# A change to a kernel

A Trainium2 kernel in raw Bass. Each change is traced through the code before it is run; then its result is given, and at the end why.

## The inputs

From the reference program:

~~~python
kernel_name = 'mk_gnn_preln_d2_gnn_r64_8ac063'
~~~

The reference program's inputs, by name, type and shape:

~~~text
x: float32 [100000, 128]
src: int32 [25000]
dst: int32 [25000]
edge_attr_32: float32 [25000, 32]
edge_weight: float32 [25000]
L0_gnn_Wq: float32 [128, 128]
L0_gnn_Wk: float32 [128, 128]
L0_gnn_Wv: float32 [128, 128]
L0_gnn_We: float32 [8, 32]
L1_gnn_Wm: float32 [257, 128]
L1_gnn_bm: float32 [128]
L1_gnn_W1: float32 [256, 128]
L1_gnn_b1: float32 [128]
L1_gnn_W2: float32 [128, 128]
L1_gnn_b2: float32 [128]
~~~

## The kernel

This version passes the check below. Parts that the changes do not touch are left out, as marked.

~~~python
from contextlib import ExitStack
import numpy as np
import concourse.bass as bass
from concourse import mybir
F32 = mybir.dt.float32
BF16 = mybir.dt.bfloat16
I32 = mybir.dt.int32
U32 = mybir.dt.uint32
ALU = mybir.AluOpType
ACT = mybir.ActivationFunctionType
P = 128
D = 128
HEADS = 8
CH = D // HEADS
KA = 32
ET = 4
EC = ET * P
NT = 16
NCH = NT * P
DT = NT // ET
NL = NT + 2 * ET
ACT_TILES = 20
ROOT_STEPS = 3
ROOT_BITS = 0x5F3759DF
EPS = 1e-5
NEG = -3.0e38
NO_ROW = 1 << 20
class Step:
    def __init__(self, i, par, last, n_edges, n_nodes):
        self.i, self.par, self.last = i, par, last
        self.c = i * 2 + par
        self.edge0 = n_edges - EC if last else i * (2 * EC) + par * EC
        self.node0 = n_nodes - NCH if last else i * (2 * NCH) + par * NCH
    def edges(self):
        return bass.ds(self.edge0, EC)
    def nodes(self):
        return bass.ds(self.node0, NCH)
def gnn_two_layers(nc, x, src, dst, edge_attr, edge_weight, Wq, Wk, Wv, We, Wm, bm, W1, b1, W2, b2, out):
    N, E = x.shape[0], src.shape[0]
    STEPS = -(-E // EC)
    assert STEPS == -(-N // NCH) and STEPS % 2 == 1
    FULL = STEPS - 1
    LOOPS = (FULL - 2) // 2
    LOOPS_B = LOOPS - 1
    EPP = E // 125
    def step(c, k=0):
        if isinstance(c, Step):
            if isinstance(c.i, int):
                return step(c.c + k)
            p = c.par + k
            return Step(c.i + p // 2, p % 2, False, E, N)
        n = c + k
        return Step(n // 2, n % 2, n == FULL, E, N) if n <= FULL else None
    def run(eng, body, rounds=LOOPS):
        for c in range(2):
            body(step(c))
        with eng.Fori(1, rounds) as i:
            for par in range(2):
                body(Step(i, par, False, E, N))
        for c in range(2 * rounds, STEPS):
            body(step(c))
    with ExitStack() as ctx:
        def sb(name, shape, dt=F32):
            return ctx.enter_context(nc.sbuf_tensor(name, shape, dt))
        def sem(name):
            return ctx.enter_context(nc.semaphore(name))
        def sem2(name):
            return [sem(f"{name}_{p}") for p in range(2)]
        bank = [ctx.enter_context(nc.psum_tensor(f"bank{b}", [P, 512], F32)) for b in range(8)]
        T_ps, H_ps, O_ps, E0, E1, E2, E3, E4 = bank
        restart_row = nc.dram_tensor("restart_row", [E], F32).ap()
        last_edge = nc.dram_tensor("last_edge", [N, 1], I32).ap()
        xs_rows = nc.dram_tensor("xs_rows", [E, D], F32).ap()
        x1_rows = nc.dram_tensor("x1_rows", [E, D], F32).ap()
# ... lines 75 to 83 left out
        b2_rep = sb("b2_rep", [P, 512])
        b2_part = sb("b2_part", [P, 3, 512], BF16)
        b2_rest = sb("b2_rest", [P, 2, 512])
        b2_rows = sb("b2_rows", [P, 512], BF16)
# ... lines 88 to 105 left out
        xs = sb("xs", [P, 2, ET, D])
        xd = sb("xd", [P, 2, ET, D])
        xd_kept = sb("xd_kept", [P, 2, ET, D])
# ... lines 109 to 113 left out
        sums, diff, q4, sq, var, guess, root, root_t, root_u = (sb(n, [P, NL]) for n in (
            "sums", "diff", "q4", "sq", "var", "guess", "root", "root_t", "root_u"))
# ... lines 116 to 128 left out
        w_in, col_in, b2_in, ix_in, l_in, ew_in0 = (sem(n) for n in
                                                    ("w_in", "col_in", "b2_in", "ix_in", "l_in", "ew_in0"))
        consts_pool, consts_dve = sem("consts_pool"), sem("consts_dve")
        setup_ps, setup_sb = sem("setup_ps"), sem("setup_sb")
        b2_split = sem("b2_split")
# ... lines 134 to 139 left out
        xs_stored, x1_stored, out_stored = sem2("xs_stored"), sem2("x1_stored"), sem2("out_stored")
        table_put, table_read = sem2("table_put"), sem2("table_read")
        ys_loaded, yd_loaded, ew_loaded, restartB_loaded = (sem2(n) for n in
                                                            ("ys_loaded", "yd_loaded", "ew_loaded", "restartB_loaded"))
# ... lines 144 to 149 left out
        nodes_normed, edges_normed, edges_normed_act = sem("nodes_normed"), sem("edges_normed"), sem("edges_normed_act")
        xd_copied = sem("xd_copied")
        hsT_ps, hdT_ps, attrT_ps, q_ps, k_ps, v_ps, s_ps, acc_ps, den_ps = (sem(n) for n in
            ("hsT_ps", "hdT_ps", "attrT_ps", "q_ps", "k_ps", "v_ps", "s_ps", "acc_ps", "den_ps"))
        hsT_ok, hdT_ok, attrT_ok, q_ok, s_ok = (sem(n) for n in ("hsT_ok", "hdT_ok", "attrT_ok", "q_ok", "s_ok"))
        hT_ps, hid_ps, o_ps, hT_ok, hid_ok, out_ok = (sem(n) for n in
            ("hT_ps", "hid_ps", "o_ps", "hT_ok", "hid_ok", "out_ok"))
        qk_ok, max_ok, gap0_ok, gaps_ok, carried = (sem(n) for n in ("qk_ok", "max_ok", "gap0_ok", "gaps_ok", "carried"))
        exp_ok, den_ok, bv_ok, acc_ok, rden_ok, att_ok, x1_ok = (sem(n) for n in
            ("exp_ok", "den_ok", "bv_ok", "acc_ok", "rden_ok", "att_ok", "x1_ok"))
        phaseA_stored = sem("phaseA_stored")
        lnB, scalesB, normedB, ydB_kept = (sem(n) for n in ("lnB", "scalesB", "normedB", "ydB_kept"))
        ysT_ps, ydT_ps, m_ps, g_ps, r_ps = (sem(n) for n in ("ysT_ps", "ydT_ps", "m_ps", "g_ps", "r_ps"))
        ysT_ok, ydT_ok, msg_ok, top_ok, g_ok, row_ok = (sem(n) for n in
            ("ysT_ok", "ydT_ok", "msg_ok", "top_ok", "g_ok", "row_ok"))
        ixB_staged, endB_staged = sem("ixB_staged"), sem("endB_staged")
        attr_v = lambda s: edge_attr[s.edges(), :].rearrange("(p j) k -> p j k", j=ET)
# ... lines 167 to 171 left out
        def _(sp):
            def load_node_rows(s, half):
                t = slice(half * NT // 2, (half + 1) * NT // 2)
                sp.dma_start(x_in[:, s.par, t], nodes_v(x, s)[:, t]).then_inc(x_loaded[half][s.par], 16)
            def load_attr(s):
                sp.dma_start(attr[:, s.par], attr_v(s)).then_inc(attr_loaded[s.par], 16)
            def load_restart(s, done):
                sp.dma_start(restart[:, s.par], spread(restart_row, s)).then_inc(done[s.par], 16)
            full = FULL * EC
            for tile_, a in ((src_i, src), (dst_i, dst)):
                sp.dma_start(tile_[:, 0:FULL, :], a[0:full].rearrange("(c p j) -> p c j", p=P, j=ET)).then_inc(ix_in, 16)
                sp.dma_start(tile_[:, FULL, :], a[E - EC:E].rearrange("(p j) -> p j", j=ET)).then_inc(ix_in, 16)
            sp.dma_start(dst_l[:, :], dst.rearrange("(p j) -> p j", p=125)).then_inc(l_in, 16)
            sp.wait_ge(consts_pool, 1)
# ... lines 186 to 211 left out
            for c in range(2):
                load_restart(step(c), restart_loaded)
            def open_gate():
                sp.sem_inc(sp_gate, 1)
            def store_xs(s):
                if s.last:
                    sp.wait_ge(xs_stored[1 - s.par], 16 * s.i)
                sp.wait_ge(xs_got[s.par], 16 * ET * (s.i + 1))
                open_gate()
                sp.dma_start(rows_v(xs_rows, s), xs[:, s.par]).then_inc(xs_stored[s.par], 16)
            store_xs(step(0))
            store_xs(step(1))
            def phase_a(s):
                far = step(s, 2)
                if far:
# ... lines 227 to 229 left out
                    load_attr(far)
                    sp.wait_ge(gaps_ok, s.c + 1)
                    open_gate()
                    load_restart(far, restart_loaded)
                if far:
                    sp.wait_ge(out_ok, DT * s.c + 2)
                    open_gate()
                    load_node_rows(far, 0)
                if s.last:
                    sp.wait_ge(out_stored[1 - s.par], 16 * s.i)
                sp.wait_ge(out_ok, DT * (s.c + 1))
                open_gate()
                if far:
                    load_node_rows(far, 1)
                sp.dma_start(nodes_v(out, s), x_out[:, s.par]).then_inc(out_stored[s.par], 16)
                if s.last:
                    sp.wait_ge(x1_stored[1 - s.par], 16 * s.i)
                sp.wait_ge(x1_ok, s.c + 1)
                open_gate()
                sp.dma_start(rows_v(x1_rows, s), x1[:, s.par]).then_inc(x1_stored[s.par], 16)
            run(sp, phase_a)
            for p in range(2):
                uses = FULL // 2 + (1 - p)
                for stored in (xs_stored, x1_stored, out_stored):
                    sp.wait_ge(stored[p], 16 * uses)
            sp.sem_inc(phaseA_stored, 1)
            def load_ys(s):
                sp.dma_start(xs[:, s.par], rows_v(xs_rows, s)).then_inc(ys_loaded[s.par], 16)
            def load_yd(s):
                sp.dma_start(xd[:, s.par], rows_v(x1_rows, s)).then_inc(yd_loaded[s.par], 16)
            def load_ew(s):
                sp.dma_start(ew[:, s.par], spread(edge_weight, s)).then_inc(ew_loaded[s.par], 16)
            for c in range(2):
                load_ys(step(c))
                load_yd(step(c))
                load_ew(step(c))
                load_restart(step(c), restartB_loaded)
            sp.wait_ge(normedB, 1)
            load_ys(step(2))
            sp.wait_ge(ydB_kept, 1)
            load_yd(step(2))
            def phase_b(s):
                far, farther = step(s, 2), step(s, 3)
                if farther:
                    sp.wait_ge(normedB, s.c + 2)
                    open_gate()
                    load_ys(farther)
                    sp.wait_ge(ydB_kept, s.c + 2)
                    open_gate()
                    load_yd(farther)
                if far:
                    sp.wait_ge(msg_ok, s.c + 1)
                    open_gate()
                    load_ew(far)
                    sp.wait_ge(top_ok, s.c + 1)
                    open_gate()
                    load_restart(far, restartB_loaded)
            run(sp, phase_b, LOOPS_B)
            for p in range(2):
                uses = FULL // 2 + (1 - p)
                sp.wait_ge(out_put[p], 16 * ET * uses)
        @block.gpsimd
        def _(pool):
# ... lines 293 to 297 left out
            pool.iota(edge_i[:, 0:FULL, :], pattern=[[EC, FULL], [1, ET]], base=0, channel_multiplier=ET)
            pool.iota(edge_i[:, FULL, :], pattern=[[1, ET]], base=E - EC, channel_multiplier=ET).then_inc(consts_pool, 1)
            pool.wait_ge(consts_pool, 3)
            pool.affine_select(out=ident[:, :], in_=ident[:, :], compare_op=ALU.not_equal, fill=1.0,
# ... lines 302 to 306 left out
            pool.affine_select(out=blocks, in_=blocks, compare_op=ALU.is_ge, fill=0.0, base=CH - 1,
                               pattern=[[CH, HEADS], [0, CH]], channel_multiplier=-1).then_inc(consts_pool, 1)
            def open_gate():
                pool.sem_inc(gate, 1)
            def gather(s, first):
                pool.wait_ge(xs_got[s.par], 16 * ET * s.i)
                pool.wait_ge(xd_got[s.par], 16 * ET * s.i)
                open_gate()
                pool.tensor_copy(gather_ix[:, s.par, 0], src_i[:, bass.ds(s.c, 1), :].rearrange("p a j -> p (a j)"))
                pool.tensor_copy(gather_ix[:, s.par, 1],
                                 dst_i[:, bass.ds(s.c, 1), :].rearrange("p a j -> p (a j)")).then_inc(ix_staged, 1)
                pool.wait_ge(ix_staged, s.c + 1)
                if not first:
                    pool.wait_ge(edges_normed, s.c - 1)
                    pool.wait_ge(edges_normed_act, s.c - 1)
                    pool.wait_ge(xd_copied, s.c - 1)
                    pool.wait_ge(xs_stored[s.par], 16 * s.i)
                open_gate()
                for rows, which, got in ((xs, 0, xs_got), (xd, 1, xd_got)):
                    for j in range(ET):
                        pool.indirect_dma_start(
                            out=rows[:, s.par, j], out_offset=None, in_=x,
                            in_offset=bass.IndirectOffsetOnAxis(ap=gather_ix[:, s.par, which, j:j + 1].bitcast(U32), axis=0),
                        ).then_inc(got[s.par], 16)
            pool.wait_ge(ix_in, 7 * 16)
            gather(step(0), True)
            gather(step(1), True)
            gather(step(2), False)
            def table_columns(a, first, width):
                return a[:, bass.ds(first, width), :].rearrange("p a j -> p (a j)")
            def put_entries(k, uses, n, first, width):
                cols_ = width * ET
                pool.wait_ge(table_put[k], 16 * uses)
                open_gate()
                pool.tensor_copy(table_ix[:, k, 0, 0:cols_], table_columns(end_i, first, width))
                pool.tensor_copy(table_ix[:, k, 1, 0:cols_], table_columns(edge_i, first, width)).then_inc(table_staged, 1)
                pool.wait_ge(table_staged, n + 1)
                open_gate()
                for j in range(cols_):
                    pool.indirect_dma_start(
# ... lines 347 to 349 left out
                        bounds_check=N - 1, oob_is_err=False).then_inc(table_put[k], 16)
            def read_entries(k, uses, n, first, width):
                cols_ = width * ET
                pool.wait_ge(table_read[k], 16 * uses)
                open_gate()
                pool.tensor_copy(table_ix[:, k, 0, 0:cols_], table_columns(src_i, first, width)).then_inc(table_staged, 1)
                pool.wait_ge(table_staged, n + 1)
                open_gate()
                for j in range(cols_):
                    pool.indirect_dma_start(
                        out=table_got[:, k, j:j + 1], out_offset=None, in_=last_edge,
                        in_offset=bass.IndirectOffsetOnAxis(ap=table_ix[:, k, 0, j:j + 1].bitcast(U32), axis=0),
                    ).then_inc(table_read[k], 16)
            def keep_entries(k, uses, first, width):
                cols_ = width * ET
                pool.wait_ge(table_read[k], 16 * uses)
                open_gate()
                pool.tensor_copy(table_columns(found, first, width), table_got[:, k, 0:cols_]).then_inc(found_kept, 1)
            def phase_a(s, table_work):
                farther = step(s, 3)
                if farther:
                    gather(farther, False)
                table_work(s)
            HALF = LOOPS // 2 + 1
# ... lines 374 to 376 left out
            def put_work(s):
                put_entries(s.par, 2 * ET * s.i, s.c, s.c * 2, 2)
# ... lines 379 to 389 left out
            def keep_last(s):
                keep_entries(1 - s.par, 2 * ET * (s.i - HALF + s.par), (s.c - put_steps) * 2 - 2, 2)
            def read_work(s):
                if not (isinstance(s.i, int) and s.c == put_steps):
                    keep_last(s)
                read_entries(s.par, 2 * ET * (s.i - HALF), s.c + 1, (s.c - put_steps) * 2, 2)
# ... lines 396 to 428 left out
            def put_rows(s):
                pool.wait_ge(out_put[s.par], 16 * ET * s.i)
                open_gate()
                pool.tensor_copy(gather_ix[:, s.par, 1],
                                 end_i[:, bass.ds(s.c, 1), :].rearrange("p a j -> p (a j)")).then_inc(endB_staged, 1)
                pool.wait_ge(endB_staged, s.c + 1)
                pool.wait_ge(row_ok, s.c + 1)
                if s.last:
                    pool.wait_ge(out_put[1 - s.par], 16 * ET * s.i)
                open_gate()
                for j in range(ET):
                    pool.indirect_dma_start(
                        out=out, out_offset=bass.IndirectOffsetOnAxis(
                            ap=gather_ix[:, s.par, 1, j:j + 1].bitcast(U32), axis=0),
                        in_=x1[:, s.par, j], in_offset=None,
                        bounds_check=N - 1, oob_is_err=False).then_inc(out_put[s.par], 16)
            pool.wait_ge(phaseA_stored, 1)
            pool.wait_ge(found_kept, done)
            open_gate()
            for c in range(3):
                replace_rows(step(c))
            def phase_b(s):
                farther = step(s, 3)
                if farther:
                    replace_rows(farther)
                put_rows(s)
            run(pool, phase_b, LOOPS_B)
        @block.vector
        def _(dve):
            def row_of(s, t):
                return (x_in[:, s.par, t] if t < NT else xs[:, s.par, t - NT] if t < NT + ET
                        else xd[:, s.par, t - NT - ET])
# ... lines 461 to 465 left out
            dve.memset(top[:, :, :], 0.0)
            dve.memset(WeT[:, :, :], 0.0).then_inc(consts_dve, 1)
            dve.wait_ge(l_in, 3 * 16)
            dve.tensor_tensor(restart_l[:, :], dst_l[:, :], prev_l[:, :], ALU.not_equal).then_inc(ends_found, 1)
            dve.wait_ge(ends_found, 1)
            dve.tensor_scalar(restart_l[:, :], restart_l[:, :], NEG, None, ALU.mult).then_inc(restart_ready, 1)
            dve.wait_ge(ix_in, 7 * 16)
            dve.tensor_tensor(inner[:, :, :], dst_i[:, :, :], next_i[:, :, :], ALU.is_equal).then_inc(ends_ready, 1)
            dve.wait_ge(ends_ready, 1)
            dve.scalar_tensor_tensor(end_i[:, :, :], inner[:, :, :], float(NO_ROW), dst_i[:, :, :],
                                     ALU.mult, ALU.add).then_inc(ends_ready, 1)
            dve.wait_ge(b2_in, 16)
            for k in range(1, 4):
                dve.tensor_copy(b2_rep[:, k * D:(k + 1) * D], b2_rep[:, 0:D]).then_inc(b2_split, 1)
            dve.wait_ge(b2_split, 3)
            dve.tensor_copy(b2_part[:, 0], b2_rep[:, :]).then_inc(b2_split, 1)
            dve.wait_ge(b2_split, 4)
            dve.tensor_tensor(b2_rest[:, 0], b2_rep[:, :], b2_part[:, 0], ALU.subtract).then_inc(b2_split, 1)
            dve.wait_ge(b2_split, 5)
            dve.tensor_copy(b2_part[:, 1], b2_rest[:, 0]).then_inc(b2_split, 1)
            dve.wait_ge(b2_split, 6)
            dve.tensor_tensor(b2_rest[:, 1], b2_rest[:, 0], b2_part[:, 1], ALU.subtract).then_inc(b2_split, 1)
            dve.wait_ge(b2_split, 7)
            dve.tensor_copy(b2_part[:, 2], b2_rest[:, 1]).then_inc(b2_split, 1)
            dve.wait_ge(b2_split, 8)
            dve.wait_ge(consts_dve, 1)
            for k in range(3):
                dve.tensor_copy(b2_rows[32 * k:32 * k + 1, :], b2_part[32 * k:32 * k + 1, k]).then_inc(b2_split, 1)
            dve.wait_ge(setup_ps, 1)
            dve.tensor_scalar(WqT[:, :], E0[:, 0:P], 1.0 / np.sqrt(CH), None, ALU.mult)
            for k, w in enumerate((WkT, WvT, WdT)):
                dve.tensor_copy(w[:, :], E0[:, (k + 1) * P:(k + 2) * P])
            for j in range(ET):
                last = dve.tensor_copy(WeT[KA * j:KA * (j + 1), j], E1[KA * j:KA * (j + 1), 0:P])
            last.then_inc(setup_sb, 1)
            dve.wait_ge(setup_ps, 2)
            dve.tensor_tensor(Wh[:, :], E2[:, 0:P], W1a[:, :], ALU.add)
            dve.wait_ge(col_in, 3 * 16)
            dve.tensor_tensor(cols[:, 3:4], E3[:, 0:1], cols[:, 1:2], ALU.add).then_inc(setup_sb, 1)
            def norm_stats(row, tiles):
                for t in tiles:
                    ins = dve.bn_stats(stats[:, t], row(t))
                return ins
            ROOT0 = 4
            LAST = ROOT0 + 3 * ROOT_STEPS
            def scales(stage, mine, batch, p, a, b, free=()):
                w = slice(a, b)
                dve.wait_ge(mine, batch * LAST + stage + 1)
                if stage == 0:
                    m0, m1, v0, v1 = stats[:, w, 1], stats[:, w, 4], stats[:, w, 2], stats[:, w, 5]
                    dve.tensor_tensor(sums[:, w], m0, m1, ALU.add)
                    dve.tensor_tensor(diff[:, w], m0, m1, ALU.subtract)
                    ins = dve.tensor_tensor(q4[:, w], v0, v1, ALU.add)
                elif stage == 1:
                    dve.scalar_tensor_tensor(sq[:, w], diff[:, w], 0.25, diff[:, w], ALU.mult, ALU.mult)
                    ins = dve.tensor_scalar(q4[:, w], q4[:, w], 1.0 / D, EPS, ALU.mult, ALU.add)
                elif stage == 2:
                    ins = dve.tensor_tensor(var[:, w], q4[:, w], sq[:, w], ALU.add)
                elif stage == 3:
                    dve.tensor_scalar(guess[:, w].bitcast(I32), var[:, w].bitcast(I32), 1, None,
                                      ALU.logical_shift_right).then_inc(half_ok, 1)
                    dve.wait_ge(half_ok, batch + 1 + (STEPS + 1 if mine is lnB else 0))
                    ins = dve.tensor_scalar(root[:, w].bitcast(I32), guess[:, w].bitcast(I32), -1.0,
                                            float(ROOT_BITS), ALU.mult, ALU.add)
# ... lines 530 to 540 left out
                if stage < LAST - 1:
                    ins.then_inc(mine, 1)
                else:
                    ins.then_inc(root_ok, 1)
            def shifts(done, roots, p, a, b):
                w = slice(a, b)
                dve.wait_ge(root_ok, roots)
                dve.scalar_tensor_tensor(shift[:, p, w], sums[:, w], -0.5, rstd[:, p, w],
                                         ALU.mult, ALU.mult).then_inc(done, 1)
            def norm_rows(s, tiles, row):
                for t in tiles:
                    ins = dve.tensor_scalar(h[:, s.par, t], row(t), rstd[:, s.par, t:t + 1], shift[:, s.par, t:t + 1],
                                            ALU.mult, ALU.add)
                return ins
            edge_tiles = range(NT, NL)
            dve_tiles = range(ACT_TILES, NL)
            def edge_stats(s):
                dve.wait_ge(xs_got[s.par], 16 * ET * (s.i + 1))
                dve.wait_ge(xd_got[s.par], 16 * ET * (s.i + 1))
                return norm_stats(lambda t: row_of(s, t), edge_tiles)
            def node_stats(s, halves=range(2)):
                for half in halves:
                    dve.wait_ge(x_loaded[half][s.par], 16 * (s.i + 1))
                    ins = norm_stats(lambda t: row_of(s, t), range(half * NT // 2, (half + 1) * NT // 2))
                return ins
            def edge_rows(s):
                norm_rows(s, dve_tiles, lambda t: row_of(s, t)).then_inc(edges_normed, 1)
            def products(s):
                dve.wait_ge(k_ps, s.c + 1)
                dve.wait_ge(q_ok, s.c + 1)
                dve.wait_ge(s_ps, s.c)
                dve.tensor_tensor(qk[:, :], q_sb[:, :], E2[:, :], ALU.mult).then_inc(qk_ok, 1)
            edge_stats(step(0)).then_inc(ln, 1)
            for k in range(LAST):
                scales(k, ln, 0, 0, NT, NL)
            shifts(scales_ready, 1, 0, NT, NL)
            dve.wait_ge(scales_ready, 1)
            edge_rows(step(0))
            node_stats(step(0))
            edge_stats(step(1)).then_inc(ln, 1)
            for k in range(LAST):
                scales(k, ln, 1, 1, 0, NL)
            shifts(scales_ready, 2, 1, 0, NL)
            dve.wait_ge(scales_ready, 2)
            edge_rows(step(1))
            products(step(0))
            edge_stats(step(2))
            node_stats(step(1), [0])
            def add_rows(s, k):
                if k == 0:
                    dve.wait_ge(out_stored[s.par], 16 * s.i)
                dve.wait_ge(o_ps, DT * s.c + k + 1)
                dve.tensor_tensor(x_out[:, s.par, ET * k:ET * (k + 1)],
                                  O_ps[:, :].rearrange("p (j d) -> p j d", j=ET),
                                  x_in[:, s.par, ET * k:ET * (k + 1)], ALU.add).then_inc(out_ok, 1)
            SEAM = FULL * EC - (E - EC)
            def phase_a(s):
# ... lines 598 to 601 left out
                def scale(*stages):
                    for k in stages:
                        if nxt:
                            scales(k, ln, s.c + 2, s.par, *tiles, free=[(nodes_normed, DT * s.c), (edges_normed_act, s.c + 1)])
# ... lines 606 to 646 left out
                dve.tensor_tensor(heads, heads, rden[:, :, :].rearrange("p j g -> p (j g)").unsqueeze(2)
                                  .broadcast_to([P, ET * HEADS, CH]), ALU.mult).then_inc(att_ok, 1)
                scale(*range(10, LAST))
                if nxt:
                    shifts(scales_ready, s.c + 3, s.par, *tiles)
                dve.wait_ge(att_ok, s.c + 1)
                dve.wait_ge(xd_copied, s.c + 1)
                dve.wait_ge(x1_stored[s.par], 16 * s.i)
                dve.tensor_tensor(x1[:, s.par], E4[:, :].rearrange("p (j d) -> p j d", j=ET),
                                  xd_kept[:, s.par], ALU.add).then_inc(x1_ok, 1)
                if far:
                    dve.wait_ge(scales_ready, s.c + 3)
                    dve.wait_ge(hdT_ps, s.c + 1)
                    edge_rows(far)
                add_rows(s, 2)
                if farther:
                    edge_stats(farther)
                if far:
                    node_stats(far, [0])
                add_rows(s, 3)
            run(dve, phase_a)
            def stats_b(s):
                dve.wait_ge(ys_replaced[s.par], 16 * ET * (s.i + 1))
                dve.wait_ge(yd_loaded[s.par], 16 * (s.i + 1))
                norm_stats(lambda t: row_of(s, t), edge_tiles).then_inc(lnB, 1)
            A_BATCHES = STEPS + 1
# ... lines 673 to 677 left out
            def phase_b(s):
                far = step(s, 2)
                before = EC - 1 - SEAM if s.last else EC - 1
                def scale(*stages):
                    for k in stages:
                        if far:
                            scales(k, lnB, s.c + 2, s.par, NT, NL, [(normedB, s.c + 1)])
                dve.wait_ge(m_ps, s.c + 1)
                dve.wait_ge(ew_loaded[s.par], 16 * (s.i + 1))
                dve.scalar_tensor_tensor(msg[:, :], ew[:, s.par], cols[:, 2:3], E2[:, :],
                                         ALU.mult, ALU.add).then_inc(msg_ok, 1)
                dve.wait_ge(msg_ok, s.c + 1)
                dve.wait_ge(restartB_loaded[s.par], 16 * (s.i + 1))
                dve.wait_ge(g_ps, s.c)
                dve.tensor_tensor_scan(top[:, s.par], restart[:, s.par], msg[:, :], top[:, 1 - s.par, before:before + 1],
                                       ALU.add, ALU.max).then_inc(top_ok, 1)
                if far:
                    stats_b(far)
                scale(*range(LAST))
                if far:
                    shifts(scalesB, A_BATCHES + s.c + 3, s.par, NT, NL)
                dve.wait_ge(r_ps, s.c + 1)
                dve.wait_ge(out_put[s.par], 16 * ET * s.i)
                dve.wait_ge(ydB_kept, s.c + 1)
                dve.tensor_tensor(x1[:, s.par], E4[:, :].rearrange("p (j d) -> p j d", j=ET),
                                  xd_kept[:, s.par], ALU.add).then_inc(row_ok, 1)
            run(dve, phase_b, LOOPS_B)
        @block.scalar
        def _(act):
            def turned(dst_tile, src_bank, func=ACT.Relu):
                return act.activation(dst_tile.rearrange("f (p j) -> f j p", j=ET),
                                      src_bank[:, :].rearrange("f (j p) -> f j p", j=ET), func)
            def normalise(s, tiles, p):
                for t in tiles:
                    row = (x_in[:, s.par, t] if t < NT else xs[:, s.par, t - NT] if t < NT + ET
                           else xd[:, s.par, t - NT - ET])
                    ins = act.activation(h[:, s.par, t], row, ACT.Relu, bias=shift[:, p, t:t + 1],
                                         scale=rstd[:, p, t:t + 1])
                return ins
            def keep_xd(s):
                act.wait_ge(xd_got[s.par], 16 * ET * (s.i + 1))
                act.activation(xd_kept[:, s.par], xd[:, s.par], ACT.Copy).then_inc(xd_copied, 1)
            act_edges = range(NT, ACT_TILES)
            def edge_columns(s):
                act.wait_ge(hsT_ps, s.c + 1)
                if not (isinstance(s.i, int) and s.c == 0):
                    act.wait_ge(v_ps, s.c - 1)
                turned(hsT[:, s.par], E0).then_inc(hsT_ok, 1)
                act.wait_ge(hdT_ps, s.c + 1)
                act.wait_ge(q_ps, s.c)
                turned(hdT[:, 0], E1).then_inc(hdT_ok, 1)
                act.wait_ge(attrT_ps, s.c + 1)
                act.wait_ge(s_ps, s.c)
                act.activation(attrT[:, :], E2[:, 0:P], ACT.Copy).then_inc(attrT_ok, 1)
            def queries(s):
                act.wait_ge(q_ps, s.c + 1)
                act.wait_ge(qk_ok, s.c)
                act.activation(q_sb[:, :], E1[:, :], ACT.Copy).then_inc(q_ok, 1)
            def scores(s):
                act.wait_ge(s_ps, s.c + 1)
                act.wait_ge(gaps_ok, s.c)
                act.activation(s_sb[:, :], E0[:, :], ACT.Copy).then_inc(s_ok, 1)
            def part(s, k):
                normalise(s, range(ET * k, ET * (k + 1)), 1 - s.par).then_inc(nodes_normed, 1)
# ... lines 742 to 751 left out
            def phase_a(s):
                nxt, far = step(s, 1), step(s, 2)
                def evac_h(k):
                    n = DT * s.c + k
                    act.wait_ge(hT_ps, n + 1)
                    act.wait_ge(hid_ps, n - 1 if k else n)
                    act.activation(hT[:, k % 2], T_ps[:, :], ACT.Relu).then_inc(hT_ok, 1)
                def evac_hid(k):
                    n = DT * s.c + k
                    act.wait_ge(hid_ps, n + 1)
                    act.wait_ge(o_ps, n - 1 if k else n)
                    act.activation(hid[:, k % 2], H_ps[:, :], ACT.Relu, bias=cols[:, 1:2]).then_inc(hid_ok, 1)
                evac_h(0)
# ... lines 765 to 767 left out
                evac_hid(0)
                act.wait_ge(gaps_ok, s.c + 1)
                act.activation(ga[:, :], ga[:, :], ACT.Exp)
                act.activation(gb[:, :], gb[:, :], ACT.Exp).then_inc(exp_ok, 1)
# ... lines 772 to 778 left out
                evac_hid(2)
                evac_h(3)
                if nxt:
                    act.wait_ge(scales_ready, s.c + 3)
                    act.wait_ge(hT_ps, DT * s.c)
                    part(nxt, 0)
                    scores(nxt)
                evac_hid(3)
                if far:
                    act.wait_ge(hdT_ps, s.c + 1)
                    normalise(far, act_edges, s.par).then_inc(edges_normed_act, 1)
                    act.wait_ge(x1_ok, s.c + 1)
                    keep_xd(far)
            run(act, phase_a)
            def columns_b(s):
                act.wait_ge(ysT_ps, s.c + 1)
                act.wait_ge(m_ps, s.c)
                turned(hsT[:, 0], E0).then_inc(ysT_ok, 1)
                act.wait_ge(ydT_ps, s.c + 1)
                if not (isinstance(s.i, int) and s.c == 0):
                    act.wait_ge(g_ps, s.c - 1)
                turned(hdT[:, s.par], E1).then_inc(ydT_ok, 1)
            def keep_yd(s):
                act.wait_ge(yd_loaded[s.par], 16 * (s.i + 1))
                act.activation(xd_kept[:, s.par], xd[:, s.par], ACT.Copy).then_inc(ydB_kept, 1)
            keep_yd(step(0))
            for c in range(2):
                act.wait_ge(scalesB, c + 1)
                normalise(step(c), range(NT, NL), c).then_inc(normedB, 1)
            columns_b(step(0))
            def phase_b(s):
                nxt, far = step(s, 1), step(s, 2)
                if nxt:
                    columns_b(nxt)
                    act.wait_ge(row_ok, s.c)
                    keep_yd(nxt)
                act.wait_ge(g_ps, s.c + 1)
                act.wait_ge(r_ps, s.c)
                act.activation(hidB[:, :], E3[:, :], ACT.Relu, bias=cols[:, 3:4]).then_inc(g_ok, 1)
                if far:
                    act.wait_ge(scalesB, s.c + 3)
                    act.wait_ge(ydT_ps, s.c + 1)
                    normalise(far, range(NT, NL), s.par).then_inc(normedB, 1)
            run(act, phase_b, LOOPS_B)
        @block.tensor
        def _(pe):
# ... lines 825 to 828 left out
            pe.transpose(E1[:, 0:P], we_rows[:, :, :].rearrange("p j k -> p (j k)"), ident[:, :]).then_inc(setup_ps, 1)
            pe.wait_ge(setup_sb, 1)
            pe.wait_ge(col_in, 3 * 16)
            pe.matmul(E2[:, 0:P], WdT[:, :], W1b[:, :], start=True, stop=True)
            pe.matmul(E3[:, 0:1], W1b[:, :], cols[:, 0:1], start=True, stop=True).then_inc(setup_ps, 1)
            pe.wait_ge(setup_sb, 2)
            pe.wait_ge(b2_split, 11)
            def turn(bank_, s, first):
                for j in range(ET):
                    ins = pe.transpose(bank_[:, j * P:(j + 1) * P], h[:, s.par, first + j], ident[:, :])
                return ins
            def rows_out(bank_, hidden):
                pe.matmul(bank_[:, :], ones_bf[:, :], b2_rows[:, :], start=True, stop=False, skip_group_check=True)
                for j in range(ET):
                    ins = pe.matmul(bank_[:, j * P:(j + 1) * P], hidden(j), W2s[:, :],
                                    start=False, stop=True, skip_group_check=True)
                return ins
            def edge_columns(s):
                pe.wait_ge(edges_normed, s.c + 1)
                pe.wait_ge(edges_normed_act, s.c + 1)
                pe.wait_ge(s_ok, s.c)
                turn(E0, s, NT).then_inc(hsT_ps, 1)
                pe.wait_ge(q_ok, s.c)
                turn(E1, s, NT + ET).then_inc(hdT_ps, 1)
                pe.wait_ge(attr_loaded[s.par], 16 * (s.i + 1))
                pe.wait_ge(qk_ok, s.c)
                pe.transpose(E2[:, 0:P], attr[:, s.par].rearrange("p j k -> p (j k)"), ident[:, :]).then_inc(attrT_ps, 1)
            def queries_keys(s):
                pe.wait_ge(hdT_ok, s.c + 1)
                pe.matmul(E1[:, :], WqT[:, :], hdT[:, 0], start=True, stop=True).then_inc(q_ps, 1)
                pe.wait_ge(hsT_ok, s.c + 1)
                pe.wait_ge(attrT_ok, s.c + 1)
                pe.matmul(E2[:, :], WkT[:, :], hsT[:, s.par], start=True, stop=True).then_inc(k_ps, 1)
            def scores(s):
                pe.wait_ge(qk_ok, s.c + 1)
                pe.matmul(E0[:, :], head_sum[:, :], qk[:, :], start=True, stop=False, skip_group_check=True)
                for j in range(ET):
                    ins = pe.matmul(E0[:, j::ET], WeT[:, j], attrT[:, :], start=False, stop=True, skip_group_check=True)
                ins.then_inc(s_ps, 1)
# ... lines 868 to 870 left out
            def phase_a(s):
                nxt = step(s, 1)
                def turn_h(k):
                    pe.wait_ge(nodes_normed, DT * s.c + k + 1)
                    pe.wait_ge(hT_ok, DT * s.c + k)
                    turn(T_ps, s, ET * k).then_inc(hT_ps, 1)
                def hidden(k):
                    n = DT * s.c + k
                    pe.wait_ge(hT_ok, n + 1)
                    pe.wait_ge(hid_ok, n)
                    pe.matmul(H_ps[:, :], W1a[:, :], hT[:, k % 2], start=True, stop=True).then_inc(hid_ps, 1)
                def second(k):
                    n = DT * s.c + k
                    pe.wait_ge(hid_ok, n + 1)
                    pe.wait_ge(out_ok, n)
                    rows_out(O_ps, lambda j: hid[:, k % 2, j * P:(j + 1) * P]).then_inc(o_ps, 1)
                pe.wait_ge(x1_ok, s.c)
                pe.wait_ge(hsT_ok, s.c + 1)
                pe.matmul(E4[:, :], WvT[:, :], hsT[:, s.par], start=True, stop=True).then_inc(v_ps, 1)
# ... lines 890 to 902 left out
                for j in range(ET):
                    ins = pe.transpose(E3[:, j * P:(j + 1) * P], den[:, s.par, j::ET], ident[:, :])
                ins.then_inc(den_ps, 1)
                for j in range(ET):
                    ins = pe.transpose(E4[:, j * P:(j + 1) * P], acc[:, s.par, j::ET], ident[:, :])
                ins.then_inc(acc_ps, 1)
                turn_h(3)
                second(2)
                if nxt:
                    scores(nxt)
                hidden(3)
                second(3)
            run(pe, phase_a)
            pe.wait_ge(x1_ok, STEPS)
            def columns_b(s):
                pe.wait_ge(normedB, s.c + 1)
                pe.wait_ge(ysT_ok, s.c)
                turn(E0, s, NT).then_inc(ysT_ps, 1)
                pe.wait_ge(ydT_ok, s.c)
                turn(E1, s, NT + ET).then_inc(ydT_ps, 1)
            def messages(s):
                pe.wait_ge(ysT_ok, s.c + 1)
                pe.wait_ge(msg_ok, s.c)
                pe.matmul(E2[:, :], Ws[:, :], hsT[:, 0], start=True, stop=True).then_inc(m_ps, 1)
            columns_b(step(0))
            messages(step(0))
            def phase_b(s):
                nxt = step(s, 1)
                if nxt:
                    columns_b(nxt)
                pe.wait_ge(ydT_ok, s.c + 1)
                pe.wait_ge(g_ok, s.c)
                pe.matmul(E3[:, :], Wh[:, :], hdT[:, s.par], start=True, stop=False)
                if nxt:
                    messages(nxt)
                pe.wait_ge(top_ok, s.c + 1)
                pe.matmul(E3[:, :], W1b[:, :], top[:, s.par], start=False, stop=True).then_inc(g_ps, 1)
                pe.wait_ge(g_ok, s.c + 1)
                pe.wait_ge(row_ok, s.c)
                rows_out(E4, lambda j: hidB[:, j::ET]).then_inc(r_ps, 1)
            run(pe, phase_b, LOOPS_B)
_INS = ["x", "src", "dst", "edge_attr_32", "edge_weight", "L0_gnn_Wq", "L0_gnn_Wk", "L0_gnn_Wv", "L0_gnn_We",
        "L1_gnn_Wm", "L1_gnn_bm", "L1_gnn_W1", "L1_gnn_b1", "L1_gnn_W2", "L1_gnn_b2"]
def kernel(**inputs):
# ... lines 947 to 950 left out
    for name in _INS:
        a = np.ascontiguousarray(inputs[name])
        arrays[f"in_{name}"] = a
        args.append(nc.dram_tensor(f"in_{name}", a.shape, mybir.dt.from_np(a.dtype), kind="ExternalInput").ap())
    shape = inputs["x"].shape
    args.append(nc.dram_tensor("out_x", shape, F32, kind="ExternalOutput").ap())
# ... lines 957 to 959 left out
~~~

## The check

Each version is built for the chip and then run in the instruction-level simulator with its race detector on. The run must end, and the outputs must be finite and agree with the reference within bounds. A version can fail by a data race, a semaphore race, a deadlock, NaN or inf, wrong values, a read of memory that it has not written, or a refusal by the build. The simulator fills memory that was never written with NaN and refuses most reads of bytes that still belong to an earlier tile.

## Change 1, to the kernel above

~~~diff
--- before.py
+++ after.py
@@ -157,7 +157,7 @@
         qk_ok, max_ok, gap0_ok, gaps_ok, carried = (sem(n) for n in ("qk_ok", "max_ok", "gap0_ok", "gaps_ok", "carried"))
         exp_ok, den_ok, bv_ok, acc_ok, rden_ok, att_ok, x1_ok = (sem(n) for n in
             ("exp_ok", "den_ok", "bv_ok", "acc_ok", "rden_ok", "att_ok", "x1_ok"))
-        phaseA_stored = sem("phaseA_stored")
+        x1_all_stored, out_all_stored = sem("x1_all_stored"), sem("out_all_stored")
         lnB, scalesB, normedB, ydB_kept = (sem(n) for n in ("lnB", "scalesB", "normedB", "ydB_kept"))
         ysT_ps, ydT_ps, m_ps, g_ps, r_ps = (sem(n) for n in ("ysT_ps", "ydT_ps", "m_ps", "g_ps", "r_ps"))
         ysT_ok, ydT_ok, msg_ok, top_ok, g_ok, row_ok = (sem(n) for n in
@@ -236,38 +236,53 @@
                     open_gate()
                     load_node_rows(far, 0)
                 if s.last:
+                    first_loads()
+                    store_x1(s)
+                    sp.wait_ge(x1_stored[s.par], 16 * (s.i + 1))
+                    sp.wait_ge(x1_stored[1 - s.par], 16 * s.i)
+                    sp.sem_inc(x1_all_stored, 1)
                     sp.wait_ge(out_stored[1 - s.par], 16 * s.i)
                 sp.wait_ge(out_ok, DT * (s.c + 1))
                 open_gate()
                 if far:
                     load_node_rows(far, 1)
                 sp.dma_start(nodes_v(out, s), x_out[:, s.par]).then_inc(out_stored[s.par], 16)
+                if not s.last:
+                    store_x1(s)
+            def store_x1(s):
                 if s.last:
                     sp.wait_ge(x1_stored[1 - s.par], 16 * s.i)
                 sp.wait_ge(x1_ok, s.c + 1)
                 open_gate()
                 sp.dma_start(rows_v(x1_rows, s), x1[:, s.par]).then_inc(x1_stored[s.par], 16)
-            run(sp, phase_a)
-            for p in range(2):
-                uses = FULL // 2 + (1 - p)
-                for stored in (xs_stored, x1_stored, out_stored):
-                    sp.wait_ge(stored[p], 16 * uses)
-            sp.sem_inc(phaseA_stored, 1)
             def load_ys(s):
                 sp.dma_start(xs[:, s.par], rows_v(xs_rows, s)).then_inc(ys_loaded[s.par], 16)
             def load_yd(s):
                 sp.dma_start(xd[:, s.par], rows_v(x1_rows, s)).then_inc(yd_loaded[s.par], 16)
             def load_ew(s):
                 sp.dma_start(ew[:, s.par], spread(edge_weight, s)).then_inc(ew_loaded[s.par], 16)
-            for c in range(2):
-                load_ys(step(c))
-                load_yd(step(c))
-                load_ew(step(c))
-                load_restart(step(c), restartB_loaded)
+            def first_loads():
+                sp.wait_ge(edges_normed, STEPS)
+                sp.wait_ge(edges_normed_act, STEPS)
+                sp.wait_ge(xd_copied, STEPS)
+                for p in range(2):
+                    sp.wait_ge(xs_stored[p], 16 * (FULL // 2 + (1 - p)))
+                    sp.wait_ge(x1_stored[p], 16 * (FULL // 2 - 1))
+                for c in (1, 0):
+                    load_ys(step(c))
+                    load_yd(step(c))
+                    load_ew(step(c))
+                for c in (1, 0):
+                    sp.wait_ge(gaps_ok, STEPS - c)
+                    load_restart(step(c), restartB_loaded)
+            run(sp, phase_a)
             sp.wait_ge(normedB, 1)
             load_ys(step(2))
             sp.wait_ge(ydB_kept, 1)
             load_yd(step(2))
+            for p in range(2):
+                sp.wait_ge(out_stored[p], 16 * (FULL // 2 + (1 - p)))
+            sp.sem_inc(out_all_stored, 1)
             def phase_b(s):
                 far, farther = step(s, 2), step(s, 3)
                 if farther:
@@ -316,13 +331,15 @@
                 pool.tensor_copy(gather_ix[:, s.par, 1],
                                  dst_i[:, bass.ds(s.c, 1), :].rearrange("p a j -> p (a j)")).then_inc(ix_staged, 1)
                 pool.wait_ge(ix_staged, s.c + 1)
-                if not first:
-                    pool.wait_ge(edges_normed, s.c - 1)
-                    pool.wait_ge(edges_normed_act, s.c - 1)
-                    pool.wait_ge(xd_copied, s.c - 1)
-                    pool.wait_ge(xs_stored[s.par], 16 * s.i)
-                open_gate()
                 for rows, which, got in ((xs, 0, xs_got), (xd, 1, xd_got)):
+                    if not first:
+                        if rows is xs:
+                            pool.wait_ge(edges_normed_act, s.c - 1)
+                            pool.wait_ge(xs_stored[s.par], 16 * s.i)
+                        else:
+                            pool.wait_ge(edges_normed, s.c - 1)
+                            pool.wait_ge(xd_copied, s.c - 1)
+                    open_gate()
                     for j in range(ET):
                         pool.indirect_dma_start(
                             out=rows[:, s.par, j], out_offset=None, in_=x,
@@ -433,6 +450,8 @@
                                  end_i[:, bass.ds(s.c, 1), :].rearrange("p a j -> p (a j)")).then_inc(endB_staged, 1)
                 pool.wait_ge(endB_staged, s.c + 1)
                 pool.wait_ge(row_ok, s.c + 1)
+                if isinstance(s.i, int) and s.c == 0:
+                    pool.wait_ge(out_all_stored, 1)
                 if s.last:
                     pool.wait_ge(out_put[1 - s.par], 16 * ET * s.i)
                 open_gate()
@@ -442,7 +461,7 @@
                             ap=gather_ix[:, s.par, 1, j:j + 1].bitcast(U32), axis=0),
                         in_=x1[:, s.par, j], in_offset=None,
                         bounds_check=N - 1, oob_is_err=False).then_inc(out_put[s.par], 16)
-            pool.wait_ge(phaseA_stored, 1)
+            pool.wait_ge(x1_all_stored, 1)
             pool.wait_ge(found_kept, done)
             open_gate()
             for c in range(3):
@@ -474,23 +493,6 @@
             dve.wait_ge(ends_ready, 1)
             dve.scalar_tensor_tensor(end_i[:, :, :], inner[:, :, :], float(NO_ROW), dst_i[:, :, :],
                                      ALU.mult, ALU.add).then_inc(ends_ready, 1)
-            dve.wait_ge(b2_in, 16)
-            for k in range(1, 4):
-                dve.tensor_copy(b2_rep[:, k * D:(k + 1) * D], b2_rep[:, 0:D]).then_inc(b2_split, 1)
-            dve.wait_ge(b2_split, 3)
-            dve.tensor_copy(b2_part[:, 0], b2_rep[:, :]).then_inc(b2_split, 1)
-            dve.wait_ge(b2_split, 4)
-            dve.tensor_tensor(b2_rest[:, 0], b2_rep[:, :], b2_part[:, 0], ALU.subtract).then_inc(b2_split, 1)
-            dve.wait_ge(b2_split, 5)
-            dve.tensor_copy(b2_part[:, 1], b2_rest[:, 0]).then_inc(b2_split, 1)
-            dve.wait_ge(b2_split, 6)
-            dve.tensor_tensor(b2_rest[:, 1], b2_rest[:, 0], b2_part[:, 1], ALU.subtract).then_inc(b2_split, 1)
-            dve.wait_ge(b2_split, 7)
-            dve.tensor_copy(b2_part[:, 2], b2_rest[:, 1]).then_inc(b2_split, 1)
-            dve.wait_ge(b2_split, 8)
-            dve.wait_ge(consts_dve, 1)
-            for k in range(3):
-                dve.tensor_copy(b2_rows[32 * k:32 * k + 1, :], b2_part[32 * k:32 * k + 1, k]).then_inc(b2_split, 1)
             dve.wait_ge(setup_ps, 1)
             dve.tensor_scalar(WqT[:, :], E0[:, 0:P], 1.0 / np.sqrt(CH), None, ALU.mult)
             for k, w in enumerate((WkT, WvT, WdT)):
@@ -515,12 +517,11 @@
                     m0, m1, v0, v1 = stats[:, w, 1], stats[:, w, 4], stats[:, w, 2], stats[:, w, 5]
                     dve.tensor_tensor(sums[:, w], m0, m1, ALU.add)
                     dve.tensor_tensor(diff[:, w], m0, m1, ALU.subtract)
-                    ins = dve.tensor_tensor(q4[:, w], v0, v1, ALU.add)
+                    ins = dve.scalar_tensor_tensor(q4[:, w], v0, EPS * D, v1, ALU.add, ALU.add)
                 elif stage == 1:
-                    dve.scalar_tensor_tensor(sq[:, w], diff[:, w], 0.25, diff[:, w], ALU.mult, ALU.mult)
-                    ins = dve.tensor_scalar(q4[:, w], q4[:, w], 1.0 / D, EPS, ALU.mult, ALU.add)
+                    ins = dve.scalar_tensor_tensor(sq[:, w], diff[:, w], 0.25, diff[:, w], ALU.mult, ALU.mult)
                 elif stage == 2:
-                    ins = dve.tensor_tensor(var[:, w], q4[:, w], sq[:, w], ALU.add)
+                    ins = dve.scalar_tensor_tensor(var[:, w], q4[:, w], 1.0 / D, sq[:, w], ALU.mult, ALU.add)
                 elif stage == 3:
                     dve.tensor_scalar(guess[:, w].bitcast(I32), var[:, w].bitcast(I32), 1, None,
                                       ALU.logical_shift_right).then_inc(half_ok, 1)
@@ -576,6 +577,23 @@
             shifts(scales_ready, 1, 0, NT, NL)
             dve.wait_ge(scales_ready, 1)
             edge_rows(step(0))
+            dve.wait_ge(b2_in, 16)
+            for k in range(1, 4):
+                dve.tensor_copy(b2_rep[:, k * D:(k + 1) * D], b2_rep[:, 0:D]).then_inc(b2_split, 1)
+            dve.wait_ge(b2_split, 3)
+            dve.tensor_copy(b2_part[:, 0], b2_rep[:, :]).then_inc(b2_split, 1)
+            dve.wait_ge(b2_split, 4)
+            dve.tensor_tensor(b2_rest[:, 0], b2_rep[:, :], b2_part[:, 0], ALU.subtract).then_inc(b2_split, 1)
+            dve.wait_ge(b2_split, 5)
+            dve.tensor_copy(b2_part[:, 1], b2_rest[:, 0]).then_inc(b2_split, 1)
+            dve.wait_ge(b2_split, 6)
+            dve.tensor_tensor(b2_rest[:, 1], b2_rest[:, 0], b2_part[:, 1], ALU.subtract).then_inc(b2_split, 1)
+            dve.wait_ge(b2_split, 7)
+            dve.tensor_copy(b2_part[:, 2], b2_rest[:, 1]).then_inc(b2_split, 1)
+            dve.wait_ge(b2_split, 8)
+            dve.wait_ge(consts_dve, 1)
+            for k in range(3):
+                dve.tensor_copy(b2_rows[32 * k:32 * k + 1, :], b2_part[32 * k:32 * k + 1, k]).then_inc(b2_split, 1)
             node_stats(step(0))
             edge_stats(step(1)).then_inc(ln, 1)
             for k in range(LAST):
@@ -661,9 +679,9 @@
                 add_rows(s, 2)
                 if farther:
                     edge_stats(farther)
+                add_rows(s, 3)
                 if far:
                     node_stats(far, [0])
-                add_rows(s, 3)
             run(dve, phase_a)
             def stats_b(s):
                 dve.wait_ge(ys_replaced[s.par], 16 * ET * (s.i + 1))
@@ -782,8 +800,9 @@
                     act.wait_ge(scales_ready, s.c + 3)
                     act.wait_ge(hT_ps, DT * s.c)
                     part(nxt, 0)
+                evac_hid(3)
+                if nxt:
                     scores(nxt)
-                evac_hid(3)
                 if far:
                     act.wait_ge(hdT_ps, s.c + 1)
                     normalise(far, act_edges, s.par).then_inc(edges_normed_act, 1)
@@ -801,6 +820,7 @@
             def keep_yd(s):
                 act.wait_ge(yd_loaded[s.par], 16 * (s.i + 1))
                 act.activation(xd_kept[:, s.par], xd[:, s.par], ACT.Copy).then_inc(ydB_kept, 1)
+            act.wait_ge(x1_ok, STEPS)
             keep_yd(step(0))
             for c in range(2):
                 act.wait_ge(scalesB, c + 1)
@@ -832,7 +852,6 @@
             pe.matmul(E2[:, 0:P], WdT[:, :], W1b[:, :], start=True, stop=True)
             pe.matmul(E3[:, 0:1], W1b[:, :], cols[:, 0:1], start=True, stop=True).then_inc(setup_ps, 1)
             pe.wait_ge(setup_sb, 2)
-            pe.wait_ge(b2_split, 11)
             def turn(bank_, s, first):
                 for j in range(ET):
                     ins = pe.transpose(bank_[:, j * P:(j + 1) * P], h[:, s.par, first + j], ident[:, :])
@@ -908,10 +927,11 @@
                 ins.then_inc(acc_ps, 1)
                 turn_h(3)
                 second(2)
+                hidden(3)
                 if nxt:
                     scores(nxt)
-                hidden(3)
                 second(3)
+            pe.wait_ge(b2_split, 11)
             run(pe, phase_a)
             pe.wait_ge(x1_ok, STEPS)
             def columns_b(s):
~~~

### Trace

1. Hunks in order.
 - Semaphores: `phaseA_stored` becomes `x1_all_stored` and `out_all_stored`.
 - SP: `store_x1` is split out. `first_loads` moves the phase B loads of xs, xd, ew and restart into the last `phase_a`. The out-stored signal moves later.
 - Pool: `gather` splits its waits between xs and xd. `put_rows` waits for `out_all_stored` at step 0, and the phase B entry waits for `x1_all_stored`.
 - DVE: the b2 split block moves behind `edge_rows(step(0))`. The eps arithmetic changes in stages 0 to 2. `add_rows(s, 3)` goes before `node_stats`.
 - ACT: `evac_hid(3)` goes before `scores(nxt)`, and there is a new `x1_ok` wait before `keep_yd(step(0))`.
 - PE: the b2 wait moves to just before the phase A run, and `hidden(3)` goes before `scores(nxt)`.

2. Python names. `phase_a` names `first_loads` and `store_x1` before their definitions, but it is called only by `run(sp, phase_a)`, which now follows both. `load_ys`, `load_yd` and `load_ew` are also defined before that call. No printed use of `phaseA_stored` remains.

3. Do the early loads overwrite live rows? FULL is even, so the last step has par 0 and i = FULL/2. The readers of xs and xd are the statistics, the two normalisers, the xd copy and the xs store.
 - `edges_normed` counts steps 0, 1 and each far step, so it reaches STEPS at step FULL-2. `edges_normed_act` and `xd_copied` do the same.
 - `xs_stored` is awaited at FULL/2+1 and FULL/2 uses, the full totals.
 - Statistics precede the normalisers through `ln` and `scales_ready`.
 All readers in both slots are covered.

4. Are the x1_rows bytes of steps 0 and 1 in DRAM? The wait is `x1_stored[p] >= 16 * (FULL // 2 - 1)`, one use short of those already issued. Could a later store's partial increments fill it? The Trainium skill's DMA page warns of two DMAs sharing one semaphore. Here DVE waits `x1_stored[s.par] >= 16 * s.i` before producing x1, and SP stores only after `x1_ok`, so two stores of one parity never fly together. With FULL at least 4, the threshold includes the i = 0 store. The unfinished stores lie in the last rows and do not touch steps 0 and 1.

5. Restart slots. For c = 1 the wait is `gaps_ok >= STEPS-1`, which is step FULL-1, the last user of par 1. For c = 0 it is STEPS, the last step. This is the same release as `load_restart(far, ...)` with `s.c + 1`. Any use of ew in phase A would be in left-out lines. The printed code shows no phase A reader, and nothing is concluded from the unseen part.

6. Can SP block the work it waits for? At the last step no far load remains.
 - DVE's x1 needs `x1_stored[0] >= 16*FULL/2`, which is the stores through FULL-2, all issued.
 - `add_rows` needs `out_stored[0]` at the same index, also issued.
 - The gaps need restart of the last step, issued at FULL-2.
 So `gaps_ok` reaches STEPS and `x1_ok` reaches STEPS without SP's new sequence. SP then stores x1, waits for both parities, signals, and stores out. No cycle appears.

7. Phase B starts before the out stores finish. What now lacks an order?
 - x1[:,0] is rewritten after `r_ps`. DVE has earlier waited for `ys_replaced`, which Pool produces after `x1_all_stored`, and that includes the last x1 store.
 - xd_kept[:,0] is rewritten by `keep_yd(step(0))`. Its reader is the last DVE x1 addition, and the new `act.wait_ge(x1_ok, STEPS)` closes it. `keep_yd(1)` waits only for `row_ok >= 0`, but the same earlier wait covers xd_kept[:,1].
 - rstd, shift and h edge tiles: Pool starts after SP has seen both normaliser counts, and PE turned the last h before x1.
 - DRAM out: `put_rows(0)` waits for `out_all_stored`, reached once both out_stored totals hold, and Pool order covers later steps. Run begins with integer step 0, so the condition fires.

8. Does `out_all_stored` close a loop? SP first needs `normedB >= 1` and `ydB_kept >= 1`, which need only ys/yd of step 0 and Pool's replacements. Pool does `replace_rows(0..2)`, and `replace_rows(3)` before `put_rows(0)`. Load 2 is issued before the out wait. Load 3 is issued after it and after `normedB >= 2`. The out stores depend on nothing in Pool's phase B. The interior of `replace_rows` is left out, but printed signals close no cycle.

9. Gather split. Tiles 16 to 19 are xs and `ACT_TILES = 20`, so ACT alone normalises xs and DVE alone normalises xd (20 to 23). Does dropping `edges_normed` for xs expose `edge_stats`? At a far step ACT has waited `scales_ready >= s.c + 3`, whose scales consumed those statistics, before `edges_normed_act`. The wait `xs_stored[s.par] >= 16*i` keeps the store's read. For xd, `edges_normed` and `xd_copied` cover DVE and ACT. The first non-first gather, c = 2, needs counts of 1, reachable from the prologue. `gather_ix` rewriting still waits for both got semaphores.

10. The b2 move also moves `dve.wait_ge(consts_dve, 1)` past the WeT copies. Is the WeT memset still complete before `tensor_copy(WeT...)`? The memset precedes the `restart_l` comparison, and DVE waits for that comparison's `ends_found`. The Trainium skill gives VectorE as strict FIFO, so a later instruction's completed increment covers the earlier memset. The copies to b2_rows still wait for `consts_dve` and `b2_split` 8.

11. PE's `b2_split >= 11` now stands before `run(pe, phase_a)`. b2_rows is read only in `rows_out`, first called in `second` inside the run. DVE reaches the block after `edge_rows(step(0))`, which needs setup and gathers, not phase A of PE. Counts are 3+1+1+1+1+1+3 = 11.

12. Arithmetic: q4 = v0 + 128*eps + v1, then var = q4/128 + 0.25*diff². This equals the old form apart from rounding. Stage 1 still makes one `mine` increment through sq, and stage 2 waits for it, so q4 and sq are complete. The forms have two tensors and one immediate, as elsewhere.

13. PE's tail is second(2), hidden(3), scores(nxt), second(3). ACT's is part(nxt,0), evac_hid(3), scores(nxt). `hidden(3)` needs hT_ok 4c+4 and hid_ok 4c+3, both given before ACT's evac_hid(3). That needs hid_ps 4c+4 and o_ps 4c+2, both already issued. PE's scores then needs `qk_ok`, as before, and second(3) has its hid_ok. E0 reuse is guarded by explicit `hsT_ok`, `s_ok` and `s_ps` waits.

14. DVE's `add_rows(s, 3)` before `node_stats(far, [0])` reads x_in half 1. Its replacement load waits for `out_ok` 4(c+1), and half 0 was released at 4c+2. The order no longer delays that load and makes no new dependence.

15. No fault was found. The riskiest new access is the early `load_yd` into xd while phase A still runs, closed by `sp.wait_ge(xd_copied, STEPS)` with `edges_normed`. The xd_kept overwrite is closed by `act.wait_ge(x1_ok, STEPS)`. The remaining doubt is the left-out ew and `replace_rows` lines. The forecast is a pass.

Verdict before the run: it passes the check (chance of passing: 83 in 100).

### Result

The version passed the check.

## Why change 1 passed

A near version failed with a data race:

~~~text
RaceCondition: Single-core race (core 0)
WRITE(xd_kept) without proper synchronization with prior op READ(xd_kept) which is DVE instruction #3135, but this WRITE is only synchronized with DVE instructions through #3132.
Prior Instruction I-2732 : DVE TensorTensor wait:S[x1_stored_0]>=384 out=[dt.float32@x1_set:[[1024, 128], [1, 512]]] in=[dt.float32@bank7_set:[[512, 128], [1, 512]], dt.float32@xd_kept_set:[[1024, 128], [1, 512]]] op=AluOpType.add  update:S[x1_ok]++1
[cut]
~~~

From that version to this one (the hunks that bear on the fault; 6 others are left out):

~~~diff
--- before.py
+++ after.py
@@ -821,4 +821,5 @@
                 act.wait_ge(yd_loaded[s.par], 16 * (s.i + 1))
                 act.activation(xd_kept[:, s.par], xd[:, s.par], ACT.Copy).then_inc(ydB_kept, 1)
+            act.wait_ge(x1_ok, STEPS)
             keep_yd(step(0))
             for c in range(2):
~~~

The weakest point is `xd_kept[:, 0]`. The last step has i = 384/16 = 24 and par 0, and its x1 addition reads that slot. `keep_yd(step(0))` rewrites the slot, guarded inside only by `act.wait_ge(yd_loaded[s.par], 16 * (s.i + 1))`.

In the passing kernel SP issued that load only after full `x1_stored` totals, so `yd_loaded` implied that the last addition was done. Change 1 issues the load in `first_loads()`, before `store_x1(s)` of the last step. The load's completion then says nothing about that addition. The added `act.wait_ge(x1_ok, STEPS)`, with STEPS = 49, restores the order, because the last addition makes the 49th increment.

The near version lacks that line. Its message names the read as DVE #3135, an addition over `xd_kept` waiting for `x1_stored_0>=384` and incrementing `x1_ok`. The write is synchronized with DVE only through #3132. The printed part of the message does not show the writer. In the printed code the only writes of that slot after the last step's read are the ACT copies in `keep_yd`, the first of them in `keep_yd(step(0))`, which the added wait holds back.

The rule comes from the message: a write must be ordered after the prior read. The architecture page agrees that unsynced engines are a real hazard. No chip run is shown: not run.

The trace in hindsight. The forecast was right. Step 7 decided it, naming the `xd_kept[:,0]` rewrite, its last reader and the new wait; step 15 repeats it, though it ranks the early `load_yd` first. Step 7 has one false phrase: "`keep_yd(1)` waits only for `row_ok >= 0`". `keep_yd` also waits for `yd_loaded[1]` to reach 16. The conclusion stands: the `x1_ok` wait covers slot 1 too, and SP has in any case seen `x1_ok` of its last reader, step 47, before it issues that load. Step 8 is also too narrow where it says that `normedB` and `ydB_kept` "need only" the step 0 loads and Pool's replacements: `keep_yd(step(0))` now also needs `x1_ok` at 49. That addition waits for nothing in phase B, so no loop appears.

Step 3 rests on left-out ACT lines for the counts of steps 0 and 1. Steps 5 and 8 mark their left-out lines. The pass settles, in the simulator only, the open doubts about `ew` and the inside of `replace_rows`.

To carry over. When a load is issued earlier, list every wait that relied on its completion to imply that another engine had finished, here `yd_loaded` for the last read of `xd_kept`, and look for a direct wait that replaces it.
